# A change to a kernel

A Trainium2 kernel in Tile. Each change is traced through the code before it is run; then its result is given, and at the end why.

## The inputs

From the reference program:

~~~python
kernel_name = 'mk_xattn_seq_d1_seqx_r4_c0a098'
~~~

The reference program's inputs, by name, type and shape:

~~~text
x: float32 [2, 1024, 256]
ctx_768: float32 [2, 154, 192]
L0_xattn_ln1_g: float32 [256]
L0_xattn_ln1_b: float32 [256]
L0_xattn_ln2_g: float32 [256]
L0_xattn_ln2_b: float32 [256]
L0_xattn_ln3_g: float32 [256]
L0_xattn_ln3_b: float32 [256]
L0_xattn_sa_wq: float32 [256, 1024]
L0_xattn_sa_wk: float32 [256, 1024]
L0_xattn_sa_wv: float32 [256, 1024]
L0_xattn_sa_wo: float32 [1024, 256]
L0_xattn_sa_bo: float32 [256]
L0_xattn_ca_wq: float32 [256, 1024]
L0_xattn_ca_wk: float32 [192, 1024]
L0_xattn_ca_wv: float32 [192, 1024]
L0_xattn_ca_wo: float32 [1024, 256]
L0_xattn_ca_bo: float32 [256]
L0_xattn_ff_w1: float32 [256, 2048]
L0_xattn_ff_b1: float32 [2048]
L0_xattn_ff_w2: float32 [1024, 256]
L0_xattn_ff_b2: float32 [256]
~~~

## The kernel

This version passes the check below.

~~~python
from contextlib import ExitStack
import concourse.bass as bass
import concourse.tile as tile
from concourse import mybir
from concourse.masks import make_identity
from concourse._compat import with_exitstack
F32 = mybir.dt.float32
AF = mybir.ActivationFunctionType
ALU = mybir.AluOpType
AX = mybir.AxisListType
P = 128
EPS = 1e-5
@with_exitstack
def tile_transformer_block(ctx: ExitStack, tc: tile.TileContext, a: dict, out: bass.AP):
    nc = tc.nc
    x, cond = a["x"], a["ctx_768"]
    w = {k[len("L0_xattn_"):]: v for k, v in a.items() if k.startswith("L0_xattn_")}
    B, S, D = x.shape
    T, DC = cond.shape[1:]
    DA = w["sa_wq"].shape[1]
    DF = w["ff_w2"].shape[0]
    DH = 64
    NPAIR = DA // (2 * DH)
    HP = NPAIR // 2
    NT = S // P
    GT = 4
    NG = NT // GT
    NC = D // P
    CC = DC // 2
    KP = T // 2
    KB = 32
    NB = -(-T // KB)
    VC = 2 * P
    HB = 512
    QG = 2 * KB
    QH = S // 2
    GH = QH // QG
    NK = HB // KB
    TG = HB // T
    NF = DF // P
    SH = GH // 2
    TF = 2
    LAG = SH // 2
    scale = DH ** -0.5
    const = ctx.enter_context(tc.tile_pool(name="const", bufs=1))
    wpool = ctx.enter_context(tc.tile_pool(name="w", bufs=2))
    p2 = ctx.enter_context(tc.tile_pool(name="p2", bufs=2))
    small = ctx.enter_context(tc.tile_pool(name="small", bufs=4))
    pt_ = ctx.enter_context(tc.tile_pool(name="pt", bufs=2))
    pp_ = ctx.enter_context(tc.tile_pool(name="pp", bufs=6))
    ps_s = ctx.enter_context(tc.tile_pool(name="ps_s", bufs=2, space=bass.MemoryType.PSUM))
    ps_m = ctx.enter_context(tc.tile_pool(name="ps_m", bufs=2, space=bass.MemoryType.PSUM))
    ps_o = ctx.enter_context(tc.tile_pool(name="ps_o", bufs=2, space=bass.MemoryType.PSUM))
    def mm_tile(name):
        return ps_m.tile([P, HB], F32, tag="mm", name=name)
    def sum_tile(name):
        return ps_o.tile([P, HB], F32, tag="po", name=name)
    xt = {}
    for b in range(B):
        for g in range(NG):
            t = const.tile([P, GT, D], F32, tag=f"x{b}{g}", name=f"x{b}{g}")
            nc.sync.dma_start(
                out=t, in_=x[b, g * GT * P:(g + 1) * GT * P, :].rearrange("(t p) d -> p t d", p=P)
            )
            xt[b, g] = t
    names = ["ln1_g", "ln1_b", "ln2_g", "ln2_b", "ln3_g", "ln3_b", "ff_b1"]
    n_rows = sum(w[n].shape[0] // P for n in names)
    rows = pp_.tile([n_rows, P], F32, tag="P", name="rows")
    row_of, r = {}, 0
    for n in names:
        k = w[n].shape[0] // P
        nc.scalar.dma_start(out=rows[r:r + k, :], in_=w[n].rearrange("(r p) -> r p", p=P))
        row_of[n] = r
        r += k
    bias = {}
    def load_bias(n):
        bias[n] = p2.tile([P, D], F32, tag="bias", name=n)
        nc.scalar.dma_start(out=bias[n], in_=w[n].partition_broadcast(P))
    load_bias("sa_bo")
    load_bias("ca_bo")
    def load_rows(pool, tag, name, src, p):
        c = src.shape[0] // p
        t = pool.tile([p, c, src.shape[1]], F32, tag=tag, name=name)
        nc.sync.dma_start(out=t, in_=src.rearrange("(c p) f -> p c f", p=p))
        return t
    def load_slice(name, c0, n, p):
        return load_rows(wpool, name[3:], f"{name}_{c0}", w[name][:, c0:c0 + n], p)
    wsl, wo = {}, {}
    def load_pair(kind, pr):
        p = P if kind == "sa" else CC
        wsl[kind, pr, "q"] = load_slice(kind + "_wq", pr * P, P, P)
        wsl[kind, pr, "k"] = load_slice(kind + "_wk", pr * P, P, p)
        if kind == "sa":
            wsl[kind, pr, "v"] = load_slice(kind + "_wv", pr * P, P, p)
        elif pr % 2 == 0:
            wsl[kind, pr, "v"] = load_slice(kind + "_wv", pr * P, VC, p)
    def load_out(kind):
        wo[kind] = load_rows(const, "wo", kind + "_wo", w[kind + "_wo"], P)
    load_pair("sa", 0)
    load_pair("sa", 1)
    load_out("sa")
    power = const.tile([P, GT], F32, tag="power", name="power")
    nc.gpsimd.memset(power, -0.5)
    ident = const.tile([P, P], F32, tag="ident", name="ident")
    make_identity(nc, ident)
    cols = const.tile([P, n_rows], F32, tag="cols", name="cols")
    pt = mm_tile("p_rows")
    nc.tensor.transpose(pt[:, :n_rows], rows, ident[:n_rows, :n_rows])
    nc.vector.tensor_copy(cols, pt[:, :n_rows])
    hT, vs, qk, oT = {}, {}, {}, {}
    spare = {"bank": mm_tile}
    added = set()
    def norm_pieces(kind, b, scaler=None):
        ln, bo = {"sa": ("ln1", "sa_bo"), "ca": ("ln2", "ca_bo"), "ff": ("ln3", "ff_b2")}[kind]
        g0, b0 = row_of[ln + "_g"], row_of[ln + "_b"]
        st = {}
        def stats(t):
            if t == 0:
                st["hT"] = hT[kind, b] = p2.tile([P, NC, S], F32, tag="hT", name=f"hT_{ln}_{b}")
            if t % GT == 0:
                st["mv"] = small.tile([P, GT, 2], F32, tag="mv", name=f"mv_{ln}_{b}_{t}")
            s6 = small.tile([P, 6], F32, tag="st", name=f"st_{ln}_{b}_{t}")
            nc.vector.bn_stats(s6, xt[b, t // GT][:, t % GT, :])
            nc.vector.bn_aggr(st["mv"][:, t % GT, :], s6)
        def deviations(g):
            var = small.tile([P, GT], F32, tag="var", name=f"var_{ln}_{b}_{g}")
            nc.gpsimd.tensor_scalar(
                var, st["mv"][:, :, 1], EPS, 1.0, op0=ALU.add, op1=ALU.mult
            )
            st["rstd"] = small.tile([P, GT], F32, tag="rstd", name=f"rstd_{ln}_{b}_{g}")
            nc.gpsimd.tensor_tensor(st["rstd"], var, power, ALU.pow)
            st["off"] = small.tile([P, GT], F32, tag="off", name=f"off_{ln}_{b}_{g}")
            nc.gpsimd.tensor_tensor(st["off"], st["mv"][:, :, 0], st["rstd"], ALU.mult)
            nc.gpsimd.tensor_scalar(st["off"], st["off"], -1.0, 1.0, op0=ALU.mult, op1=ALU.mult)
        def normalize(g, i0):
            xg = xt[b, g]
            if i0 == 0:
                st["xn"] = pp_.tile([P, GT, D], F32, tag="P", name=f"xn_{ln}_{b}_{g}")
            for i in range(i0, i0 + 2):
                nc.scalar.activation(
                    st["xn"][:, i, :], xg[:, i, :], AF.Identity,
                    bias=st["off"][:, i:i + 1], scale=st["rstd"][:, i:i + 1],
                )
        def turn(g, c):
            ph = spare["bank"](f"ph_{ln}_{b}_{g}_{c}")
            for i in range(GT):
                nc.tensor.transpose(
                    ph[:, i * P:(i + 1) * P], st["xn"][:, i, c * P:(c + 1) * P], ident
                )
            own = st["hT"][:, c, g * GT * P:(g + 1) * GT * P]
            gain, shift = cols[:, g0 + c:g0 + c + 1], cols[:, b0 + c:b0 + c + 1]
            if scaler is not None:
                return lambda: scaler.tensor_scalar(
                    own, ph, gain, shift, op0=ALU.mult, op1=ALU.add
                )
            return lambda: nc.scalar.activation(own, ph, AF.Identity, bias=shift, scale=gain)
        def add_bias(t):
            xs = xt[b, t // GT][:, t % GT, :]
            nc.gpsimd.tensor_tensor(xs, xs, bias[bo], ALU.add)
        after = {"sa": None, "ca": "sa", "ff": "ca"}[kind]
        pieces = []
        for g in range(NG):
            pieces.append([
                (False, [(after, b, half, t) for half in range(2) if after], lambda t=t: stats(t))
                for t in range(g * GT, (g + 1) * GT)
            ])
            pieces[g].append((False, (), lambda g=g: deviations(g)))
            pieces[g] += [(False, (), lambda g=g, i0=i0: normalize(g, i0)) for i0 in range(0, GT, 2)]
            pieces[g] += [(True, (), lambda g=g, c=c: turn(g, c)) for c in range(NC)]
        pieces[-1].append((False, (), lambda: later.extend(
            lambda t=t: add_bias(t) for t in range(NT))))
        return pieces
    def project_half(dst, name, wt, h, n, mul=None):
        pq = mm_tile(f"p{name}_{n}")
        for c in range(NC):
            nc.tensor.matmul(
                pq, lhsT=wt[:, c, :], rhs=h[:, c, n * HB:(n + 1) * HB],
                start=(c == 0), stop=(c == NC - 1),
            )
        if mul is None:
            dk = dst.rearrange("p (h n j) -> p n h j", h=2, j=KB)[:, n * NK // 2:(n + 1) * NK // 2]
            return lambda: nc.scalar.copy(dk, pq.rearrange("p (n h j) -> p n h j", h=2, j=KB))
        return lambda: nc.scalar.activation(dst[:, n * HB:(n + 1) * HB], pq, AF.Copy, scale=mul)
    def project_self_values(v, wt, h, b, pr, n):
        pv = mm_tile(f"pv_sa{b}_{pr}_{n}")
        for i in range(GT):
            for c in range(NC):
                nc.tensor.matmul(
                    pv[:, i * P:(i + 1) * P], lhsT=h[:, c, (n * GT + i) * P:(n * GT + i + 1) * P],
                    rhs=wt[:, c, :],
                    start=(c == 0), stop=(c == NC - 1),
                )
        own = slice(n * GT, (n + 1) * GT)
        def store():
            nc.scalar.copy(v[:, own, 0, :], pv.rearrange("p (t d) -> p t d", d=P))
            nc.sync.dma_start(out=v[:QG, own, 1, :], in_=v[QG:, own, 0, :])
            nc.sync.dma_start(out=v[QG:, own, 1, :], in_=v[:QG, own, 0, :])
        return store
    def self_pieces(b, pr):
        t = {}
        def start():
            t["h"] = hT["sa", b]
            t["q"] = p2.tile([P, S], F32, tag="QT", name=f"q_sa{b}_{pr}")
            t["k"] = p2.tile([P, S], F32, tag="KT", name=f"k_sa{b}_{pr}")
            t["v"] = pt_.tile([P, NT, 2, P], F32, tag="V", name=f"v_sa{b}_{pr}")
            qk["sa", b, pr] = (t["q"], t["k"], t["v"])
        def q(n):
            if n == 0:
                start()
            return project_half(t["q"], f"q_sa{b}_{pr}", wsl["sa", pr, "q"], t["h"], n, scale)
        def k(n):
            return project_half(t["k"], f"k_sa{b}_{pr}", wsl["sa", pr, "k"], t["h"], n)
        def v(n):
            return project_self_values(t["v"], wsl["sa", pr, "v"], t["h"], b, pr, n)
        return [lambda f=f, n=n: f(n) for f in (q, k, v) for n in range(2)]
    def out_piece(kind, b, half, t):
        o = oT[kind, b, half]
        py = mm_tile(f"py_{kind}{b}_{half}_{t}")
        for i in range(HP):
            nc.tensor.matmul(
                py[:, :D], lhsT=o[:, i, t * P:(t + 1) * P], rhs=wo[kind][:, half * HP + i, :],
                start=(i == 0), stop=(i == HP - 1),
            )
        xs = xt[b, t // GT][:, t % GT, :]
        def add():
            nc.vector.tensor_tensor(xs, py[:, :D], xs, ALU.add)
            added.add((kind, b, half, t))
        add.adds = True
        return add
    def scores(u, q, k, g):
        sc = ps_s.tile([P, 2, HB], F32, tag="s", name=f"s_{u}")
        for a4 in range(4):
            a2, h = divmod(a4, 2)
            for j in range(2):
                r = slice(j * DH, (j + 1) * DH)
                c = g * QG + a2 * KB
                nc.tensor.matmul(
                    sc[a4 * KB:(a4 + 1) * KB, j, :], lhsT=q[r, c:c + KB],
                    rhs=k[r, h * HB:(h + 1) * HB], start=True, stop=True,
                    tile_position=(j * DH, a4 * KB),
                )
        return sc
    def exponents(u, sc, st, i):
        pr = pp_.tile([P, 2, HB], F32, tag="P", name=f"p_{u}")
        for j in range(2):
            nc.scalar.activation(
                pr[:, j, :], sc[:, j, :], AF.Exp, bias=st[:, 0, 0, i, j:j + 1],
                accum_out=st[:, 0, 1, i, j:j + 1],
            )
        return pr
    def exchange(st):
        for a4 in range(4):
            o4 = a4 ^ 1
            nc.sync.dma_start(
                out=st[a4 * KB:(a4 + 1) * KB, 1], in_=st[o4 * KB:(o4 + 1) * KB, 0]
            )
    def join(u, st):
        dd = small.tile([P, 2, 4], F32, tag="dd", name=f"dd_{u}")
        neg = st[:, :, 0].rearrange("p s i j -> p s (i j)")
        nc.gpsimd.tensor_tensor(dd[:, 0, :], neg[:, 1, :], neg[:, 0, :], ALU.subtract)
        nc.gpsimd.tensor_tensor(dd[:, 1, :], neg[:, 0, :], neg[:, 1, :], ALU.subtract)
        nc.gpsimd.tensor_scalar(dd, dd, 0.0, 1.0, op0=ALU.min, op1=ALU.mult)
        ee = small.tile([P, 2, 4], F32, tag="ee", name=f"ee_{u}")
        nc.scalar.activation(ee, dd, AF.Exp)
        zz = small.tile([P, 2, 4], F32, tag="zz", name=f"zz_{u}")
        nc.gpsimd.tensor_tensor(zz, ee, st[:, :, 1].rearrange("p s i j -> p s (i j)"), ALU.mult)
        den = small.tile([P, 4], F32, tag="den", name=f"den_{u}")
        nc.gpsimd.tensor_tensor(den, zz[:, 0, :], zz[:, 1, :], ALU.add)
        return ee, den
    def weigh(po, v, pT, t):
        for e in range(2):
            for a2 in range(2):
                r = slice(a2 * QG, (a2 + 1) * QG)
                n = 2 * t + (e ^ a2)
                for j in range(2):
                    nc.tensor.matmul(
                        po[a2][j * DH:(j + 1) * DH, :QH // 2],
                        lhsT=v[r, t, e, j * DH:(j + 1) * DH], rhs=pT[r, j * NK + n, :],
                        start=(t == 0 and e == 0), stop=(t == NT - 1 and e == 1),
                        tile_position=(a2 * QG, j * DH),
                    )
    work, outs = [], []
    side, lates = [], []
    stores, adds = [], []
    later = []
    def run(piece):
        done = piece()
        if done is not None:
            (adds if getattr(done, "adds", False) else stores).append(done)
    def flush(queue):
        for fn in queue:
            fn()
        queue.clear()
    def run_work(n, n_side, bank=None):
        for _ in range(min(n, len(work))):
            run(work.pop(0))
            n -= 1
        for _ in range(min(n_side, len(side))):
            needs_bank, needs, fn = side[0]
            if needs_bank and not bank and n == 0 or not added.issuperset(needs):
                break
            if needs_bank and not bank:
                n -= 1
            spare["bank"] = bank or mm_tile
            run(fn)
            side.pop(0)
        for _ in range(min(n, len(outs))):
            run(outs.pop(0))
    def out_pieces(kind, b, half, tiles):
        outs.extend(lambda t=t: out_piece(kind, b, half, t) for t in tiles)
    units = [(b, pr) for b in range(B) for pr in range(NPAIR)]
    NU = len(units)
    SA = 2 * SH * NU
    joins, groups, halves = [], [], {}
    def scale_groups(u, st, members):
        ee, den = join(u, st)
        def reciprocals():
            rd = small.tile([P, 4], F32, tag="rd", name=f"rd_{u}")
            nc.vector.reciprocal(rd, den)
            for i, pr in enumerate(members):
                for j in range(2):
                    c = 2 * i + j
                    nc.gpsimd.tensor_scalar(
                        pr[:, j, :], pr[:, j, :], rd[:, c:c + 1], ee[:, 0, c:c + 1],
                        op0=ALU.mult, op1=ALU.mult,
                    )
                groups.append(pr)
        return reciprocals
    def turn_groups(p):
        h, g = divmod(p, SH)
        if g == 0:
            halves[h] = pt_.tile([P, 2 * NK, QH // 2], F32, tag="pT", name=f"pT_{h}")
        for i in range(2):
            c = (2 * g + i) * KB
            nc.vector.transpose(
                halves[h][:, :, c:c + KB], groups.pop(0).rearrange("p j (n k) -> p (j n) k", k=KB)
            )
    def self_values(h, part):
        b, pr = units[h // 2]
        if part == 0:
            halves[h, "po"] = [sum_tile(f"po_{h}_{a2}") for a2 in range(2)]
            if pr % HP == 0 and h % 2 == 0:
                oT["sa", b, pr // HP] = pt_.tile([P, HP, S], F32, tag="oT", name=f"o_sa{b}_{pr}")
        po = halves[h, "po"]
        for t in range(NT // 2 * part, NT // 2 * (part + 1)):
            weigh(po, qk["sa", b, pr][2], halves[h], t)
        if part == 0:
            return None
        dst = oT["sa", b, pr // HP][:, pr % HP, (h % 2) * QH:(h % 2 + 1) * QH]
        def store():
            for a2 in range(2):
                nc.scalar.copy(
                    dst.rearrange("p (g a i) -> p g a i", a=2, i=KB)[:, :, a2, :],
                    po[a2][:, :QH // 2].rearrange("p (g i) -> p g i", i=KB),
                )
        return store
    def self_first(p):
        b, pr = units[p // (2 * SH)]
        g = p % (2 * SH)
        q, k, _ = qk["sa", b, pr]
        st = small.tile([P, 2, 2, 2, 2], F32, tag="st8", name=f"st_{p}")
        sc = [scores(f"{p}_{i}", q, k, 2 * g + i) for i in range(2)]
        for i in range(2):
            nc.vector.tensor_reduce(st[:, 0, 0, i, :], sc[i], AX.X, ALU.max, negate=True)
        def then():
            members = [exponents(f"{p}_{i}", sc[i], st, i) for i in range(2)]
            late = scale_groups(*joins.pop(0)) if joins else None
            exchange(st)
            joins.append((p, st, members))
            return late
        return then
    def self_beside(ui):
        if ui + 2 < NU:
            load_pair("sa", units[ui + 2][1])
        else:
            load_pair("ca", ui + 2 - NU)
        nxt = self_pieces(*units[ui + 1]) if ui + 1 < NU else cross_pieces(*units[0])
        if ui + 1 < NU:
            work.extend(nxt)
        else:
            work.extend(nxt[:2])
            side.extend((False, (), lambda: None) for _ in range(SH - 1))
            side.append((False, (), lambda: work.extend(nxt[2:])))
        if ui >= HP:
            ob, oh = divmod((ui - HP) // HP, 2)
            t0 = (ui % HP) * 2
            out_pieces("sa", ob, oh, (t0, t0 + 1))
        if ui == 1:
            side.extend(sum(norm_pieces("sa", 1), []))
        if ui == NPAIR:
            side.extend(context_pieces())
        if ui == NPAIR + HP:
            side.extend(sum(norm_pieces("ca", 0), []))
    def self_drain(p):
        late = scale_groups(*joins.pop(0)) if joins else None
        if p - LAG < SA:
            turn_groups(p - LAG)
        if late:
            late()
        h, hg = divmod(p, SH)
        if hg >= LAG and h - 1 < 2 * NU:
            run(lambda: self_values(h - 1, hg - LAG))
    CG = [(t, min(TG, NT - t)) for t in range(0, NT, TG)]
    CA = len(CG) * NU
    ctxT = const.tile([CC, 2, B * T], F32, tag="ctxT", name="ctxT")
    crossed, pTc = {}, {}
    def context_pieces():
        t = {}
        def load(b):
            t[b] = pp_.tile([KP, 2, DC], F32, tag="P", name=f"cn{b}")
            nc.sync.dma_start(out=t[b], in_=cond[b].rearrange("(t p) d -> p t d", p=KP))
        def turn(b, c):
            pc = spare["bank"](f"pc{b}{c}")
            for i in range(2):
                nc.tensor.transpose(
                    pc[:CC, i * KP:(i + 1) * KP], t[b][:, i, c * CC:(c + 1) * CC], ident[:KP, :KP]
                )
            return lambda: nc.scalar.copy(ctxT[:, c, b * T:(b + 1) * T], pc[:CC, :T])
        return [f for b in range(B) for f in (
            (False, (), lambda b=b: load(b)), (False, (), lambda: None),
            (True, (), lambda b=b: turn(b, 0)), (True, (), lambda b=b: turn(b, 1)))]
    def cross_pieces(b, pr):
        t = {}
        def q(n):
            if n == 0:
                t["q"] = p2.tile([P, S], F32, tag="QT", name=f"q_ca{b}_{pr}")
                t["k"] = p2.tile([P, S], F32, tag="KT", name=f"k_ca{b}_{pr}")
            return project_half(t["q"], f"q_ca{b}_{pr}", wsl["ca", pr, "q"], hT["ca", b], n, scale)
        def keys(n, pk):
            for c in range(2):
                nc.tensor.matmul(
                    pk[:, n:n + T], lhsT=wsl["ca", pr, "k"][:, c, :],
                    rhs=ctxT[:, c, b * T:(b + 1) * T], start=(c == 0), stop=(c == 1),
                )
            return lambda: nc.scalar.copy(t["k"][:, :T], pk[:, n:n + T])
        def values(t0, pv):
            v = vs["ca", b]
            m = min(P, T - t0)
            for c in range(2):
                nc.tensor.matmul(
                    pv[:m, :VC], lhsT=ctxT[:, c, b * T + t0:b * T + t0 + m],
                    rhs=wsl["ca", pr, "v"][:, c, :], start=(c == 0), stop=(c == 1),
                )
            c0 = HB + t0 // P * VC
            vn = t["k"][:, c0:c0 + VC]
            def copy(k, r):
                for a4 in range(P // KB):
                    nc.sync.dma_start(
                        out=v[a4 * KB:a4 * KB + r, (t0 + k) // KB, :], in_=vn[k:k + r, :]
                    )
            def store():
                nc.scalar.copy(vn[:m, :], pv[:m, :VC])
                later.extend(lambda k=k: copy(k, min(KB, m - k)) for k in range(0, m, KB))
            return store
        def first():
            if pr % 2 == 0:
                vs["ca", b] = pt_.tile([P, NB, VC], F32, tag="V", name=f"v_ca{b}_{pr}")
                nc.gpsimd.memset(vs["ca", b][:, NB - 1, :], 0.0)
            qk["ca", b, pr] = (t["q"], t["k"], vs["ca", b], pr % 2 * P)
            pk = mm_tile(f"pk_ca{b}_{pr}")
            todo = [values(0, pk)] if pr % 2 == 0 else []
            todo.append(keys(VC, pk))
            return lambda: [fn() for fn in todo]
        def second():
            return values(P, mm_tile(f"pv_ca{b}_{pr}"))
        return [lambda: q(0), lambda: q(1), first] + ([second] if pr % 2 == 0 else [])
    def cross_first(c):
        ui, n = divmod(c, len(CG))
        b, pr = units[ui]
        t0, nt = CG[n]
        q, k, _, _ = qk["ca", b, pr]
        k = k[:, :T]
        sc = ps_s.tile([P, 2, HB], F32, tag="s", name=f"sc_{c}")
        for i in range(nt):
            for j in range(2):
                r = slice(j * DH, (j + 1) * DH)
                nc.tensor.matmul(
                    sc[:, j, i * T:(i + 1) * T], lhsT=q[r, (t0 + i) * P:(t0 + i + 1) * P],
                    rhs=k[r, :], start=True, stop=True,
                )
        neg = small.tile([P, 2, TG], F32, tag="neg", name=f"neg_{c}")
        nc.vector.tensor_reduce(
            neg[:, :, :nt], sc[:, :, :nt * T].rearrange("p j (i k) -> p j i k", k=T), AX.X, ALU.max,
            negate=True,
        )
        def then():
            pr_ = pp_.tile([P, 2, TG, NB * KB], F32, tag="P", name=f"p_{c}")
            nc.gpsimd.memset(pr_[:, :, :, T:], 0.0)
            den = small.tile([P, 2, TG], F32, tag="den", name=f"den_{c}")
            for j in range(2):
                for i in range(nt):
                    nc.scalar.activation(
                        pr_[:, j, i, :T], sc[:, j, i * T:(i + 1) * T], AF.Exp,
                        bias=neg[:, j, i:i + 1], accum_out=den[:, j, i:i + 1],
                    )
            def late():
                rden = small.tile([P, 2, TG], F32, tag="rden", name=f"rden_{c}")
                nc.vector.reciprocal(rden[:, :, :nt], den[:, :, :nt])
                for j in range(2):
                    for i in range(nt):
                        nc.gpsimd.tensor_scalar(
                            pr_[:, j, i, :T], pr_[:, j, i, :T], rden[:, j, i:i + 1], 1.0,
                            op0=ALU.mult, op1=ALU.mult,
                        )
                crossed[c] = pr_
            return late
        return then
    def cross_turn(c):
        ui, n = divmod(c, len(CG))
        t0, nt = CG[n]
        pr_ = crossed.pop(c)
        for j in range(2):
            nc.vector.transpose(
                pTc["ring"][:, ui % 3, j, :, t0 * KB:(t0 + nt) * KB].rearrange(
                    "p n (i q) -> p i n q", q=KB),
                pr_[:, j, :nt, :].rearrange("p i (n k) -> p i n k", k=KB),
            )
    def cross_values(ui, part):
        b, pr = units[ui]
        _, _, v, v0 = qk["ca", b, pr]
        if part == 0 and pr % HP == 0:
            oT["ca", b, pr // HP] = pt_.tile([P, HP, S], F32, tag="oT", name=f"o_ca{b}_{pr}")
        quarters = (2 * part, 2 * part + 1)
        po = {a4: sum_tile(f"poc_{ui}_{a4}") for a4 in quarters}
        for n in range(NB):
            for a4 in quarters:
                r = slice(a4 * KB, (a4 + 1) * KB)
                for j in range(2):
                    nc.tensor.matmul(
                        po[a4][j * DH:(j + 1) * DH, :NT * KB],
                        lhsT=v[r, n, v0 + j * DH:v0 + (j + 1) * DH],
                        rhs=pTc["ring"][r, ui % 3, j, n, :], start=(n == 0), stop=(n == NB - 1),
                        tile_position=(a4 * KB, j * DH),
                    )
        dst = oT["ca", b, pr // HP][:, pr % HP, :].rearrange(
            "p (t a q) -> p t a q", a=P // KB, q=KB)
        def store():
            for a4 in quarters:
                nc.vector.tensor_copy(
                    dst[:, :, a4, :], po[a4][:, :NT * KB].rearrange("p (t q) -> p t q", q=KB)
                )
        return store
    def cross_beside(ui):
        if ui + 2 < NU:
            load_pair("ca", units[ui + 2][1])
        if ui + 1 < NU:
            work.extend(cross_pieces(*units[ui + 1]))
        if ui == 4:
            load_out("ca")
            side.extend(sum(norm_pieces("ca", B - 1), []))
        if ui > HP:
            ob, oh = divmod((ui - HP - 1) // HP, 2)
            t0 = ((ui - HP - 1) % HP) * 2
            out_pieces("ca", ob, oh, (t0, t0 + 1))
        if ui == NPAIR + HP + 1:
            side.extend(sum(norm_pieces("ff", 0), []))
    def cross_drain(c):
        n = c - 2
        if 0 <= n < CA:
            cross_turn(n)
    def cross_weigh(c):
        for part in range(2):
            ui, n = divmod(c - len(CG) - 2 - part, len(CG))
            if n == 0 and 0 <= ui < NU:
                run(lambda: cross_values(ui, part))
    NBL = NT // TF
    FF = B * NBL * NF
    gated, sums = [], {}
    def load_gated():
        wf = pt_.tile([P, 2 * NK, QH // 2], F32, tag="pT", name="wf").rearrange("p a b -> p (a b)")
        n1 = NC * 2 * DF
        w1 = wf[:, :n1].rearrange("p (c f) -> p c f", c=NC)
        w2 = wf[:, n1:n1 + NF * D].rearrange("p (f d) -> p f d", f=NF)
        for c in range(NC):
            nc.sync.dma_start(out=w1[:, c, :], in_=w["ff_w1"][c * P:(c + 1) * P, :])
        nc.sync.dma_start(out=w2, in_=w["ff_w2"].rearrange("(f p) d -> p f d", p=P))
        return w1, w2
    def gate_slot(k):
        blk, f = divmod(k, NF)
        b, t0 = divmod(blk * TF, NT)
        b1 = row_of["ff_b1"]
        h = hT["ff", b]
        if f == 0:
            sums[blk, "u"] = pt_.tile([P, NF, TF * P], F32, tag="V", name=f"u{blk}")
        pa = ps_s.tile([P, 2, HB], F32, tag="s", name=f"pa{k}")
        for half in (1, 0):
            for c in range(NC):
                nc.tensor.matmul(
                    pa[:, half, :TF * P],
                    lhsT=w1[:, c, half * DF + f * P:half * DF + (f + 1) * P],
                    rhs=h[:, c, t0 * P:(t0 + TF) * P], start=(c == 0), stop=(c == NC - 1),
                )
        gate = pp_.tile([P, TF * P], F32, tag="P", name=f"gate{k}")
        nc.scalar.activation(
            gate, pa[:, 1, :TF * P], AF.Gelu, bias=cols[:, b1 + NF + f:b1 + NF + f + 1]
        )
        nc.vector.scalar_tensor_tensor(
            sums[blk, "u"][:, f, :], pa[:, 0, :TF * P], cols[:, b1 + f:b1 + f + 1], gate,
            op0=ALU.add, op1=ALU.mult,
        )
        gated.append(k)
    def sum_slot():
        k = gated.pop(0)
        blk, f = divmod(k, NF)
        b, t0 = divmod(blk * TF, NT)
        if f == 0:
            sums[blk] = [sum_tile(f"pf{blk}_{i}") for i in range(TF)]
        for i in range(TF):
            nc.tensor.matmul(
                sums[blk][i][:, :D], lhsT=sums[blk, "u"][:, f, i * P:(i + 1) * P], rhs=w2[:, f, :],
                start=(f == 0), stop=(f == NF - 1),
            )
        if f < NF - 1:
            return None
        def store():
            for i in range(TF):
                t = t0 + i
                xs = xt[b, t // GT][:, t % GT, :]
                nc.vector.tensor_tensor(xs, sums[blk][i][:, :D], xs, ALU.add)
            t = t0 % GT
            nc.sync.dma_start(
                out=out[b, t0 * P:(t0 + TF) * P, :].rearrange("(t p) d -> p t d", p=P),
                in_=xt[b, t0 // GT][:, t:t + TF, :],
            )
        return store
    with tc.manual_schedule():
        g0, (*g1, biases) = (
            [fn for _, _, fn in part] for part in norm_pieces("sa", 0, nc.vector)
        )
        q0, q1, k0, k1, *values = self_pieces(*units[0])
        spare["bank"] = sum_tile
        for piece in (
            g0[:-NC] + g1[:GT + 1] + g0[-NC:] + g1[GT + 1:-NC] + [q0, k0] + g1[-NC:] + [k1]
        ):
            run(piece)
            flush(stores)
        work.extend([q1] + values)
        run(biases)
        for p in range(SA):
            if p % (2 * SH) == 0:
                self_beside(p // (2 * SH))
            then = self_first(p)
            flush(stores)
            late = then()
            if p >= LAG:
                turn_groups(p - LAG)
            flush(adds)
            if late:
                late()
            if later:
                later.pop(0)()
            h, hg = divmod(p, SH)
            if h == 0 or hg < LAG:
                full = hg % 2 == 0 or outs and p < SA - 2 * SH
                run_work(2 if full else 1, 1, sum_tile)
            else:
                if h > 0:
                    run(lambda: self_values(h - 1, hg - LAG))
                run_work(0, 1, mm_tile)
        for c in range(CA):
            if c == 0:
                pTc["ring"] = pt_.tile(
                    [P, 2 * NK, QH // 2], F32, tag="pT", name="pT_ca"
                ).rearrange("p a b -> p (a b)")[:, :3 * 2 * NB * NT * KB].rearrange(
                    "p (u j n q) -> p u j n q", u=3, j=2, n=NB)
            if c == SH + 1:
                out_pieces("sa", B - 1, 1, range(NT))
            if c == SH + LAG:
                w1, w2 = load_gated()
                load_bias("ff_b2")
            if c % len(CG) == 0:
                cross_beside(c // len(CG))
            flush(adds)
            then = cross_first(c)
            flush(stores)
            flush(lates)
            lates.append(then())
            if c <= SH:
                self_drain(SA + c)
            cross_drain(c)
            cross_weigh(c)
            flush(stores)
            run_work(2, 3, sum_tile if c % len(CG) == 1 else None)
            for _ in range(min(2, len(later))):
                later.pop(0)()
        for k in range(FF):
            c = CA + k
            flush(adds)
            gate_slot(k)
            flush(stores)
            flush(lates)
            if k == 3 * len(CG):
                side.extend(sum(norm_pieces("ff", B - 1), []))
            cross_drain(c)
            cross_weigh(c)
            flush(stores)
            if k == 0:
                out_pieces("ca", B - 1, 0, range(NT - TF, NT))
            if k == len(CG) + 2:
                out_pieces("ca", B - 1, 1, range(NT))
            if k >= len(CG) + 2:
                for _ in range(min(2, len(gated) - 1)):
                    run(sum_slot)
                flush(stores)
            run_work(2, 1)
            if later:
                later.pop(0)()
        while gated:
            run(sum_slot)
            flush(stores)
_INS = [
    "x", "ctx_768",
    "L0_xattn_ln1_g", "L0_xattn_ln1_b", "L0_xattn_ln2_g", "L0_xattn_ln2_b",
    "L0_xattn_ln3_g", "L0_xattn_ln3_b",
    "L0_xattn_sa_wq", "L0_xattn_sa_wk", "L0_xattn_sa_wv", "L0_xattn_sa_wo", "L0_xattn_sa_bo",
    "L0_xattn_ca_wq", "L0_xattn_ca_wk", "L0_xattn_ca_wv", "L0_xattn_ca_wo", "L0_xattn_ca_bo",
    "L0_xattn_ff_w1", "L0_xattn_ff_b1", "L0_xattn_ff_w2", "L0_xattn_ff_b2",
]
def kernel(**inputs):
    import numpy as _np
    import concourse.bacc as _bacc
    from concourse.bass_utils import run_bass_kernel_spmd as _run
    nc = _bacc.Bacc("TRN2", target_bir_lowering=False, num_devices=1)
    arrays, args = {}, {}
    for name in _INS:
        v = _np.ascontiguousarray(inputs[name])
        arrays[f"in_{name}_dram"] = v
        args[name] = nc.dram_tensor(
            f"in_{name}_dram", v.shape, mybir.dt.from_np(v.dtype), kind="ExternalInput"
        ).ap()
    shape = arrays["in_x_dram"].shape
    out = nc.dram_tensor("out_0_dram", shape, F32, kind="ExternalOutput").ap()
    with tile.TileContext(nc) as tc:
        tile_transformer_block(tc, args, out)
    r = _run(nc, [arrays], core_ids=[0])
    return r.results[0]["out_0_dram"]
~~~

## The check

Each version is built for the chip and then run in the instruction-level simulator with its race detector on. The run must end, and the outputs must be finite and agree with the reference within bounds. A version can fail by a data race, a semaphore race, a deadlock, NaN or inf, wrong values, a read of memory that it has not written, or a refusal by the build. The simulator fills memory that was never written with NaN and refuses most reads of bytes that still belong to an earlier tile. Tile gives a tile its slot at its first write; tiles of one tag take their slots in the order in which the code first writes them, while other ready work may be reordered; a deadlock over slots is found when the kernel is built.

## Change 1, to the kernel above

~~~diff
--- before.py
+++ after.py
@@ -43,6 +43,7 @@
     LAG = SH // 2
     scale = DH ** -0.5
     const = ctx.enter_context(tc.tile_pool(name="const", bufs=1))
+    one = ctx.enter_context(tc.tile_pool(name="one", bufs=1))
     wpool = ctx.enter_context(tc.tile_pool(name="w", bufs=2))
     p2 = ctx.enter_context(tc.tile_pool(name="p2", bufs=2))
     small = ctx.enter_context(tc.tile_pool(name="small", bufs=4))
@@ -55,14 +56,17 @@
         return ps_m.tile([P, HB], F32, tag="mm", name=name)
     def sum_tile(name):
         return ps_o.tile([P, HB], F32, tag="po", name=name)
-    xt = {}
-    for b in range(B):
-        for g in range(NG):
-            t = const.tile([P, GT, D], F32, tag=f"x{b}{g}", name=f"x{b}{g}")
-            nc.sync.dma_start(
-                out=t, in_=x[b, g * GT * P:(g + 1) * GT * P, :].rearrange("(t p) d -> p t d", p=P)
-            )
-            xt[b, g] = t
+    xt = {
+        (b, g): const.tile([P, GT, D], F32, tag=f"x{b}{g}", name=f"x{b}{g}")
+        for b in range(B) for g in range(NG)
+    }
+    def load_x(queue, b, t):
+        queue.dma_start(
+            out=xt[b, t // GT][:, t % GT:t % GT + 2, :],
+            in_=x[b, t * P:(t + 2) * P, :].rearrange("(t p) d -> p t d", p=P),
+        )
+    for t in range(0, NT, 2):
+        load_x(nc.sync, 0, t)
     names = ["ln1_g", "ln1_b", "ln2_g", "ln2_b", "ln3_g", "ln3_b", "ff_b1"]
     n_rows = sum(w[n].shape[0] // P for n in names)
     rows = pp_.tile([n_rows, P], F32, tag="P", name="rows")
@@ -74,14 +78,13 @@
         r += k
     bias = {}
     def load_bias(n):
-        bias[n] = p2.tile([P, D], F32, tag="bias", name=n)
+        bias[n] = one.tile([P, D], F32, tag="bias", name=n)
         nc.scalar.dma_start(out=bias[n], in_=w[n].partition_broadcast(P))
     load_bias("sa_bo")
-    load_bias("ca_bo")
-    def load_rows(pool, tag, name, src, p):
+    def load_rows(pool, tag, name, src, p, queue=nc.sync):
         c = src.shape[0] // p
         t = pool.tile([p, c, src.shape[1]], F32, tag=tag, name=name)
-        nc.sync.dma_start(out=t, in_=src.rearrange("(c p) f -> p c f", p=p))
+        queue.dma_start(out=t, in_=src.rearrange("(c p) f -> p c f", p=p))
         return t
     def load_slice(name, c0, n, p):
         return load_rows(wpool, name[3:], f"{name}_{c0}", w[name][:, c0:c0 + n], p)
@@ -95,11 +98,10 @@
         elif pr % 2 == 0:
             wsl[kind, pr, "v"] = load_slice(kind + "_wv", pr * P, VC, p)
     def load_out(kind):
-        wo[kind] = load_rows(const, "wo", kind + "_wo", w[kind + "_wo"], P)
+        wo[kind] = load_rows(const, "wo", kind + "_wo", w[kind + "_wo"], P, nc.scalar)
     load_pair("sa", 0)
     load_pair("sa", 1)
-    load_out("sa")
-    power = const.tile([P, GT], F32, tag="power", name="power")
+    power = const.tile([P, 2], F32, tag="power", name="power")
     nc.gpsimd.memset(power, -0.5)
     ident = const.tile([P, P], F32, tag="ident", name="ident")
     make_identity(nc, ident)
@@ -107,69 +109,94 @@
     pt = mm_tile("p_rows")
     nc.tensor.transpose(pt[:, :n_rows], rows, ident[:n_rows, :n_rows])
     nc.vector.tensor_copy(cols, pt[:, :n_rows])
+    ctxT = const.tile([CC, 2, B * T], F32, tag="ctxT", name="ctxT")
+    for b in range(B):
+        cn = pp_.tile([KP, 2, DC], F32, tag="P", name=f"cn{b}")
+        nc.gpsimd.dma_start(out=cn, in_=cond[b].rearrange("(t p) d -> p t d", p=KP))
+        pc = sum_tile(f"pc{b}")
+        for c in range(2):
+            for i in range(2):
+                nc.tensor.transpose(
+                    pc[:CC, c * T + i * KP:c * T + (i + 1) * KP],
+                    cn[:, i, c * CC:(c + 1) * CC], ident[:KP, :KP],
+                )
+        nc.scalar.copy(
+            ctxT[:, :, b * T:(b + 1) * T], pc[:CC, :2 * T].rearrange("p (c k) -> p c k", c=2)
+        )
     hT, vs, qk, oT = {}, {}, {}, {}
     spare = {"bank": mm_tile}
     added = set()
-    def norm_pieces(kind, b, scaler=None):
-        ln, bo = {"sa": ("ln1", "sa_bo"), "ca": ("ln2", "ca_bo"), "ff": ("ln3", "ff_b2")}[kind]
+    def norm_pieces(kind, b):
+        ln = {"sa": "ln1", "ca": "ln2", "ff": "ln3"}[kind]
         g0, b0 = row_of[ln + "_g"], row_of[ln + "_b"]
         st = {}
         def stats(t):
             if t == 0:
                 st["hT"] = hT[kind, b] = p2.tile([P, NC, S], F32, tag="hT", name=f"hT_{ln}_{b}")
-            if t % GT == 0:
-                st["mv"] = small.tile([P, GT, 2], F32, tag="mv", name=f"mv_{ln}_{b}_{t}")
+            if t % 2 == 0:
+                st["mv", t] = small.tile([P, 2, 2], F32, tag="mv", name=f"mv_{ln}_{b}_{t}")
             s6 = small.tile([P, 6], F32, tag="st", name=f"st_{ln}_{b}_{t}")
             nc.vector.bn_stats(s6, xt[b, t // GT][:, t % GT, :])
-            nc.vector.bn_aggr(st["mv"][:, t % GT, :], s6)
-        def deviations(g):
-            var = small.tile([P, GT], F32, tag="var", name=f"var_{ln}_{b}_{g}")
-            nc.gpsimd.tensor_scalar(
-                var, st["mv"][:, :, 1], EPS, 1.0, op0=ALU.add, op1=ALU.mult
-            )
-            st["rstd"] = small.tile([P, GT], F32, tag="rstd", name=f"rstd_{ln}_{b}_{g}")
-            nc.gpsimd.tensor_tensor(st["rstd"], var, power, ALU.pow)
-            st["off"] = small.tile([P, GT], F32, tag="off", name=f"off_{ln}_{b}_{g}")
-            nc.gpsimd.tensor_tensor(st["off"], st["mv"][:, :, 0], st["rstd"], ALU.mult)
-            nc.gpsimd.tensor_scalar(st["off"], st["off"], -1.0, 1.0, op0=ALU.mult, op1=ALU.mult)
-        def normalize(g, i0):
-            xg = xt[b, g]
-            if i0 == 0:
-                st["xn"] = pp_.tile([P, GT, D], F32, tag="P", name=f"xn_{ln}_{b}_{g}")
-            for i in range(i0, i0 + 2):
+            nc.vector.bn_aggr(st["mv", t // 2 * 2][:, t % 2, :], s6)
+        def deviation(t):
+            mv = st["mv", t]
+            var = small.tile([P, 2], F32, tag="var", name=f"var_{ln}_{b}_{t}")
+            nc.gpsimd.tensor_scalar(var, mv[:, :, 1], EPS, 1.0, op0=ALU.add, op1=ALU.mult)
+            rstd = small.tile([P, 2], F32, tag="rstd", name=f"rstd_{ln}_{b}_{t}")
+            nc.gpsimd.tensor_tensor(rstd, var, power, ALU.pow)
+            off = small.tile([P, 2], F32, tag="off", name=f"off_{ln}_{b}_{t}")
+            nc.gpsimd.tensor_tensor(off, mv[:, :, 0], rstd, ALU.mult)
+            nc.gpsimd.tensor_scalar(off, off, -1.0, 1.0, op0=ALU.mult, op1=ALU.mult)
+            st["scale", t] = (rstd, off)
+        def normalize(t):
+            rstd, off = st["scale", t]
+            xn = st["xn", t] = one.tile([P, 2, D], F32, tag="xn", name=f"xn_{ln}_{b}_{t}")
+            for i in range(2):
                 nc.scalar.activation(
-                    st["xn"][:, i, :], xg[:, i, :], AF.Identity,
-                    bias=st["off"][:, i:i + 1], scale=st["rstd"][:, i:i + 1],
-                )
-        def turn(g, c):
-            ph = spare["bank"](f"ph_{ln}_{b}_{g}_{c}")
-            for i in range(GT):
-                nc.tensor.transpose(
-                    ph[:, i * P:(i + 1) * P], st["xn"][:, i, c * P:(c + 1) * P], ident
-                )
-            own = st["hT"][:, c, g * GT * P:(g + 1) * GT * P]
-            gain, shift = cols[:, g0 + c:g0 + c + 1], cols[:, b0 + c:b0 + c + 1]
-            if scaler is not None:
-                return lambda: scaler.tensor_scalar(
-                    own, ph, gain, shift, op0=ALU.mult, op1=ALU.add
-                )
-            return lambda: nc.scalar.activation(own, ph, AF.Identity, bias=shift, scale=gain)
-        def add_bias(t):
+                    xn[:, i, :], xt[b, t // GT][:, t % GT + i, :], AF.Identity,
+                    bias=off[:, i:i + 1], scale=rstd[:, i:i + 1],
+                )
+        def turn(t):
+            ph = spare["bank"](f"ph_{ln}_{b}_{t}").rearrange("p (c n) -> p c n", c=NC)
+            for i in range(2):
+                for c in range(NC):
+                    nc.tensor.transpose(
+                        ph[:, c, i * P:(i + 1) * P], st["xn", t][:, i, c * P:(c + 1) * P], ident
+                    )
+            def store():
+                for c in range(NC):
+                    nc.scalar.activation(
+                        st["hT"][:, c, t * P:(t + 2) * P], ph[:, c, :], AF.Identity,
+                        bias=cols[:, b0 + c:b0 + c + 1], scale=cols[:, g0 + c:g0 + c + 1],
+                    )
+            return store
+        return (
+            [lambda t=t: stats(t) for t in range(NT)],
+            *([lambda t=t, f=f: f(t) for t in range(0, NT, 2)] for f in (deviation, normalize, turn)),
+        )
+    def add_biases(kind, b):
+        bo = {"sa": "sa_bo", "ca": "ca_bo", "ff": "ff_b2"}[kind]
+        def add(t):
             xs = xt[b, t // GT][:, t % GT, :]
             nc.gpsimd.tensor_tensor(xs, xs, bias[bo], ALU.add)
+        later.extend(lambda t=t: add(t) for t in range(NT))
+        if b == B - 1 and kind != "ff":
+            later.append(lambda: load_bias({"sa": "ca_bo", "ca": "ff_b2"}[kind]))
+    def norm_beside(kind, b):
         after = {"sa": None, "ca": "sa", "ff": "ca"}[kind]
-        pieces = []
-        for g in range(NG):
-            pieces.append([
-                (False, [(after, b, half, t) for half in range(2) if after], lambda t=t: stats(t))
-                for t in range(g * GT, (g + 1) * GT)
-            ])
-            pieces[g].append((False, (), lambda g=g: deviations(g)))
-            pieces[g] += [(False, (), lambda g=g, i0=i0: normalize(g, i0)) for i0 in range(0, GT, 2)]
-            pieces[g] += [(True, (), lambda g=g, c=c: turn(g, c)) for c in range(NC)]
-        pieces[-1].append((False, (), lambda: later.extend(
-            lambda t=t: add_bias(t) for t in range(NT))))
-        return pieces
+        stats, deviation, normalize, turn = norm_pieces(kind, b)
+        lag = {}
+        for fns, first in ((turn, 4), (deviation, 2), (normalize, 3)):
+            for i, fn in enumerate(fns):
+                lag.setdefault(first + 2 * i, []).append(fn)
+        for k in range(NT + 3):
+            fns = lag.get(k, []) + stats[k:k + 1]
+            needs = [(after, b, half, k) for half in range(2) if after and k < NT]
+            def step(fns=fns):
+                done = [fn() for fn in fns]
+                return next((fn for fn in done if fn), None)
+            side.append((k >= 4 and k % 2 == 0, needs, step))
+        side.append((False, (), lambda: add_biases(kind, b)))
     def project_half(dst, name, wt, h, n, mul=None):
         pq = mm_tile(f"p{name}_{n}")
         for c in range(NC):
@@ -381,16 +408,14 @@
             work.extend(nxt[:2])
             side.extend((False, (), lambda: None) for _ in range(SH - 1))
             side.append((False, (), lambda: work.extend(nxt[2:])))
-        if ui >= HP:
+        if HP <= ui < NU - 2:
             ob, oh = divmod((ui - HP) // HP, 2)
             t0 = (ui % HP) * 2
             out_pieces("sa", ob, oh, (t0, t0 + 1))
         if ui == 1:
-            side.extend(sum(norm_pieces("sa", 1), []))
-        if ui == NPAIR:
-            side.extend(context_pieces())
+            norm_beside("sa", 1)
         if ui == NPAIR + HP:
-            side.extend(sum(norm_pieces("ca", 0), []))
+            norm_beside("ca", 0)
     def self_drain(p):
         late = scale_groups(*joins.pop(0)) if joins else None
         if p - LAG < SA:
@@ -402,23 +427,7 @@
             run(lambda: self_values(h - 1, hg - LAG))
     CG = [(t, min(TG, NT - t)) for t in range(0, NT, TG)]
     CA = len(CG) * NU
-    ctxT = const.tile([CC, 2, B * T], F32, tag="ctxT", name="ctxT")
     crossed, pTc = {}, {}
-    def context_pieces():
-        t = {}
-        def load(b):
-            t[b] = pp_.tile([KP, 2, DC], F32, tag="P", name=f"cn{b}")
-            nc.sync.dma_start(out=t[b], in_=cond[b].rearrange("(t p) d -> p t d", p=KP))
-        def turn(b, c):
-            pc = spare["bank"](f"pc{b}{c}")
-            for i in range(2):
-                nc.tensor.transpose(
-                    pc[:CC, i * KP:(i + 1) * KP], t[b][:, i, c * CC:(c + 1) * CC], ident[:KP, :KP]
-                )
-            return lambda: nc.scalar.copy(ctxT[:, c, b * T:(b + 1) * T], pc[:CC, :T])
-        return [f for b in range(B) for f in (
-            (False, (), lambda b=b: load(b)), (False, (), lambda: None),
-            (True, (), lambda b=b: turn(b, 0)), (True, (), lambda b=b: turn(b, 1)))]
     def cross_pieces(b, pr):
         t = {}
         def q(n):
@@ -545,15 +554,16 @@
             load_pair("ca", units[ui + 2][1])
         if ui + 1 < NU:
             work.extend(cross_pieces(*units[ui + 1]))
+        if ui == 3:
+            norm_beside("ca", B - 1)
         if ui == 4:
             load_out("ca")
-            side.extend(sum(norm_pieces("ca", B - 1), []))
         if ui > HP:
             ob, oh = divmod((ui - HP - 1) // HP, 2)
             t0 = ((ui - HP - 1) % HP) * 2
             out_pieces("ca", ob, oh, (t0, t0 + 1))
         if ui == NPAIR + HP + 1:
-            side.extend(sum(norm_pieces("ff", 0), []))
+            norm_beside("ff", 0)
     def cross_drain(c):
         n = c - 2
         if 0 <= n < CA:
@@ -624,18 +634,21 @@
             )
         return store
     with tc.manual_schedule():
-        g0, (*g1, biases) = (
-            [fn for _, _, fn in part] for part in norm_pieces("sa", 0, nc.vector)
-        )
+        stats, deviation, normalize, turn = norm_pieces("sa", 0)
         q0, q1, k0, k1, *values = self_pieces(*units[0])
         spare["bank"] = sum_tile
-        for piece in (
-            g0[:-NC] + g1[:GT + 1] + g0[-NC:] + g1[GT + 1:-NC] + [q0, k0] + g1[-NC:] + [k1]
-        ):
-            run(piece)
+        for i in range(NT // 2):
+            for piece in stats[2 * i:2 * i + 2] + [deviation[i], normalize[i], turn[i]]:
+                run(piece)
             flush(stores)
+            for piece in {GT // 2 - 1: [q0, k0], NT // 2 - 1: [k1]}.get(i, []):
+                run(piece)
+        flush(stores)
+        for t in range(0, NT, 2):
+            load_x(nc.scalar, B - 1, t)
+        load_out("sa")
         work.extend([q1] + values)
-        run(biases)
+        add_biases("sa", 0)
         for p in range(SA):
             if p % (2 * SH) == 0:
                 self_beside(p // (2 * SH))
@@ -663,11 +676,12 @@
                     [P, 2 * NK, QH // 2], F32, tag="pT", name="pT_ca"
                 ).rearrange("p a b -> p (a b)")[:, :3 * 2 * NB * NT * KB].rearrange(
                     "p (u j n q) -> p u j n q", u=3, j=2, n=NB)
+            if c == 0:
+                out_pieces("sa", B - 1, 0, range(NT // 2, NT))
             if c == SH + 1:
                 out_pieces("sa", B - 1, 1, range(NT))
             if c == SH + LAG:
                 w1, w2 = load_gated()
-                load_bias("ff_b2")
             if c % len(CG) == 0:
                 cross_beside(c // len(CG))
             flush(adds)
@@ -680,7 +694,7 @@
             cross_drain(c)
             cross_weigh(c)
             flush(stores)
-            run_work(2, 3, sum_tile if c % len(CG) == 1 else None)
+            run_work(2, 1, sum_tile if c % len(CG) == 1 else None)
             for _ in range(min(2, len(later))):
                 later.pop(0)()
         for k in range(FF):
@@ -690,7 +704,7 @@
             flush(stores)
             flush(lates)
             if k == 3 * len(CG):
-                side.extend(sum(norm_pieces("ff", B - 1), []))
+                norm_beside("ff", B - 1)
             cross_drain(c)
             cross_weigh(c)
             flush(stores)
~~~

### Trace

1. Hunks in order.
- Pool `one` (bufs=1) is added. It holds tag `bias` (was `p2`, bufs=2) and tag `xn`.
- x is loaded in two-tile pieces: batch 0 on sync, batch B-1 later on scalar.
- `ca_bo` and `ff_b2` loads move into `later`. `load_out` goes to the scalar queue, and `power` shrinks to [P,2].
- The context transposes move to the prologue, one `po` bank per batch.
- `norm_pieces` works in pairs of tiles. `norm_beside` queues 11 side steps plus `add_biases`.
- Self out pieces of units 14 and 15 move to `c == 0`.
- `norm_beside("ca", B - 1)` starts at `ui == 3` (was 4). The cross loop runs one side step per slot: `run_work(2, 1, ...)` (was 3).

2. Sizes. `project_half` with n in 0..1 fixes S=1024, so NT=8, SH=4, LAG=2. Out tiles `(ui % HP) * 2` must cover 8 tiles, so HP=4 and NPAIR=8. With B=2, NU=16. The cross K tile needs T>128 for `second`, and the ring `3 * 2 * NB * NT * KB` must fit 8192, so NB=5, TG=3, len(CG)=3, SA=128, CA=48. `"p (c n) -> p c n"` with 256 columns per c gives NC=2, D=256.

3. Does SBUF still fit? Bytes per partition, small tiles padded to 32:
- const: x 16384, wo 8192, ident 512, ctxT about 2464, cols and power 160, giving 27712.
- w 8192; p2 (hT, QT, KT) 32768; one 1024+2048=3072.
- pt 16384+65536+32768=114688; pp 24576; small about 13 tags, 1792.
The total is 212800 against about 208 KiB. It fits only narrowly on these inferred sizes.

4. Is the context prologue legal? `pc[:CC, c*T + i*KP ...]` ends at 2T, at most 320 fp32, inside one bank. It holds only transposes, so nothing accumulates. GpSimd only issues the DMA of `cn`, and PSUM is read by ScalarE. The `rows` tile and the two `cn` tiles take three of six `P` slots. Closed.

5. Does `ph` hold? Each pair writes c*256 + i*128, 512 columns in total. `store` writes `hT[:, c, t*P:(t+2)*P]` from `ph[:, c, :]`, 256 against 256. It replaces two-quantity scaling on VectorE with ACTIVATE on [P,1] bias and scale, the same form as before. Closed.

6. Can `xn`, with one slot, block? Prologue: `turn[i]` is issued before `normalize[i+1]`. Beside: normalize at k=3,5,7,9 and turn at k=4,6,8,10. Each tile's reads are issued before the next first write.

7. The `bias` slot: `ca_bo` is appended to `later` after all eight adds of batch 1. That queue is FIFO, so every `sa_bo` read precedes it and every `ca_bo` add follows it. `ff_b2` is alike.

8. Batch 1 of x: `load_x(nc.scalar, B - 1, t)` is issued in the prologue, and the first reader is `norm_beside("sa", 1)` at ui=1. The write precedes the read in the code, so the dependency is tracked.

9. Moved out pieces, and the `oT` slots. Tile `ca00` is first written by the store of `cross_values(0, 0)` at c=5 (`c - 3 - 2 == 0`) and takes the slot of `sa10`. Outs (sa,1,0,4..7) join at c=0. Work at c=0 is `cross_pieces(0,1)`, 3 pieces:
- c=0: 2 work; c=1: 1 work, 1 out; c=2: 2 outs.
- c=3 and c=4: 4 pieces of (0,2), no outs.
Tile 7 is left for c=5, after the store in the code. Does that lock? The store is on VectorE. The out matmul is on TensorE and needs an `mm` bank freed by ScalarE copies already flushed at c=5. Its own add comes later. There is no cycle among these, and ready work on other engines may run first. A scheduler holding strictly to written order across engines would stop here; the printed lines do not show what `manual_schedule` does. It stays a possible deadlock.

10. Is `hT["ca", 1]` complete before it is read? The reader is `cross_pieces(1, 0)`, units[8], queued by `cross_beside(7)` at c=21. The `run_work` at c=21 pops q(0) and q(1) first, as two work items. q(1) reads `h[:, c, 512:1024]`. The last turn (t=6, columns 768..1023) is step k=10, `first + 2*i = 4 + 6`.

11. The side steps start at c=9, one per slot. The break is `needs_bank and not bank and n == 0`. Steps 4, 6, 8 and 10 need a bank, and `bank` is given only at c%3==1.
- c=9..12: k=0,1,2,3. Their tiles 0..3 of (sa,1,1) were run at c=5,7,8,8 and added by c=9.
- c=13: k=4 with sum_tile; tiles 4 and 5 were run at c=11 and added at c=12.
- c=14: k=5. Outs tile 6 ran at c=13 and tile 7 at c=14.
- c=15: `cross_pieces(0,6)` gives 4 work items, two are popped, n=0, bank None: k=6 breaks.
- c=16: k=6. c=17: k=7.
- c=18: `cross_pieces(0,7)`, two popped, n=0: k=8 breaks.
- c=19: k=8. c=20: k=9, which normalizes tiles 6 and 7.
- c=21: q(0) and q(1) are popped, n=0, bank None: k=10 breaks.
- c=22: k=10, with its store flushed at c=23.

12. Could the count be off by one in the kernel's favour? Even if k=10 were not held at c=21, the side loop stands after the work loop, and its store is flushed later still. It must run by c=20, but 11 steps from c=9 reach c=19 only with no holds beyond one, and there are two (c=15 and c=18). Fewer available outs would only delay it more. The passing code ran up to three side steps per slot.

13. What does q(1) then read? The `hT` tag has two slots in order sa0, sa1, ca0, ca1, so ca1 lies on sa1's bytes. Columns 768..1023 have not been written under the new tile. The dependency tracker has no earlier write to order against, so the matmul reads bytes still belonging to `hT_ln1_1`. The later write at c=23 is ordered after the read, so it is not a race.

14. Remaining places. Norm `ca` 0 starts at p=96 with banks always given (`sum_tile` or `mm_tile`), so 12 steps end near p=107, before its use at p=120. Norm `sa` 1 starts at p=8, used from unit 7. Both close.

15. Weighing. The late last turn of batch 1's cross norm follows from fixed Python counts and holds on every schedule. The `oT` order at c=5 would be met at build, but has no engine cycle. The forecast is that the simulator refuses q(1)'s matmul for stale or unwritten bytes.

Verdict before the run: it reads memory that it has not written, or goes out of bounds (chance of passing: 6 in 100).

### Result

The version deadlocked.

~~~text
DeadlockException: Deadlock detected!
Tile ca_wo_10530 (needed by I-10531, InstDMACopy from kernel.py::87) is waiting for a slot of tag 'wo' of pool 'const' (bufs=1); all of that tag's slots are held by sa_wo_261.
Tile ca_wk_896_10729 (needed by I-10730, InstDMACopy from kernel.py::87) is waiting for a slot of tag 'wk' of pool 'w' (bufs=2); all of that tag's slots are held by ca_wk_640_10334, ca_wk_768_10526.
Tile pk_ca0_5_10636 (needed by I-10637, InstMatmult from kernel.py::440) is waiting for a slot of tag 'mm' of pool 'ps_m' (bufs=2); all of that tag's slots are held by pq_ca0_5_0_10586, pq_ca0_5_1_10589.
If the tiles on a line above must be live at the same time, raise bufs= for their tag or give some of them another tag.
  line 747, in kernel: with tile.TileContext(nc) as tc:
~~~

## Trying a fix

The message says that ca_wo waits for the one slot of tag 'wo', held by sa_wo. Change 1 put `load_out` on nc.scalar and added four outs at `c == 0`. Outs then run as t4 at c=1, t5 and t6 at c=2, t7 and tile 0 of (sa,1,1) at c=5, tile 1 at 7, 2 and 3 at 8, 4 and 5 at 11, 6 at 13, 7 at 14. `load_out("ca")` comes at ui=4, c=12. It blocks ScalarE before the copies of pq_ca0_5_0 and _1; pk_ca0_5 lacks an 'mm' bank, so TensorE never reaches tiles 6 and 7. ca_wk_896 is a consequence. The load must follow c=14 and precede the ca outs: ui=5. Steps 10 to 13's late hT turn needs mending too, by two side steps per slot.

~~~diff
--- before.py
+++ after.py
@@ -557,5 +557,5 @@
         if ui == 3:
             norm_beside("ca", B - 1)
-        if ui == 4:
+        if ui == HP + 1:
             load_out("ca")
         if ui > HP:
@@ -695,5 +695,5 @@
             cross_weigh(c)
             flush(stores)
-            run_work(2, 1, sum_tile if c % len(CG) == 1 else None)
+            run_work(2, 2, sum_tile if c % len(CG) == 1 else None)
             for _ in range(min(2, len(later))):
                 later.pop(0)()
~~~

At c=15 every sa out is already issued, and the first ca out runs at c=17, so the scalar load waits only on earlier code. Two side steps put k=4 at c=13, k=6 at 14, k=8 at 16 and k=10 at 17, ahead of q(1) at c=21; the last sa out stays at c=14. Normalize and turn keep their order on the one xn slot. Risks are the inferred SBUF total, only narrowly under the limit, and a fault past c=13 that the deadlock hid. Chance of passing: 84 in 100.

The patched version passed the check.

The run confirms that the two edits together build and pass; neither was run alone, and the patched version was not run on a chip. The patch cures the fault. It gives up three slots of the early request for `ca_wo`, from c=12 to c=15, and half of the cut from three side steps to one. Leaving the request at c=12 and issuing it on `nc.sync` would take the slot wait off ScalarE; that was not run. The change's "added four outs" moved them from units 14 and 15.

## Why change 1 failed

The deciding rule, from the message and the code: a slot wait on an in-order queue must not precede, on that same queue, work that the slot's release depends on, directly or through other engines. The earlier kernel also requested `ca_wo` with a self out piece left, but on `nc.sync`, so ScalarE kept freeing banks.

The second rule: the write of the bytes that a read needs must stand in the code before that read, since the read is given no wait for a write that comes later in the code.

On a chip. The build stops while the instructions are being ordered, so no program exists and nothing reaches a chip.

The trace in hindsight. No step visited the load of the second `wo` tile. Step 1 noted "`load_out` goes to the scalar queue" and left it, and step 9 examined `oT` slots only. Step 11 even wrote "Outs tile 6 ran at c=13 and tile 7 at c=14"; set beside `if ui == 4:` and bufs=1 on `const`, that shows the slot still held.

Step 9's possible deadlock did not occur: the patched version keeps that `oT` order and builds.

Steps 10, 11 and 13 hold in their result: the last turn comes at c=22, after q(1) at c=21. Step 12's aside is off: eleven steps from c=9 end at c=19 with no hold and at c=20 with one. That second fault never showed in a run, because the build stopped first and the patch mended both at once. Step 15 ranked it first, although a build deadlock is met earlier.

To carry over. When a load that must wait for a slot moves to a compute engine's queue, count which readers of the slot's old tile are issued after it, and check whether those readers depend, directly or through other engines, on anything that the same engine does behind the load, such as freeing a bank.
